# A change to a kernel

A Trainium2 kernel in Tile for eight cores. Each change is traced through the code before it is run; then its result is given, and at the end why.

## The inputs

From the reference program:

~~~python
kernel_name = 'mk_sandwich_d1_jaxref_r8_1c7572'
~~~

The reference program's inputs, by name, type and shape, before any split over the cores:

~~~text
L0_attn_hidden_states: bfloat16 [2, 1024, 128]
L0_attn_W_basis: bfloat16 [64, 128]
L0_attn_W_v: bfloat16 [128, 128]
L0_attn_b_v: bfloat16 [128]
L0_attn_W_o: bfloat16 [128, 128]
L0_attn_b_o: bfloat16 [128]
L0_ffn_gate_w: bfloat16 [64, 128]
L0_ffn_gate_bias: bfloat16 [64]
L0_ffn_Wg: bfloat16 [64, 88, 128]
L0_ffn_Wu: bfloat16 [64, 88, 128]
L0_ffn_Wd: bfloat16 [64, 128, 88]
L0_ffn_Sg: bfloat16 [176, 128]
L0_ffn_Su: bfloat16 [176, 128]
L0_ffn_Sd: bfloat16 [128, 176]
~~~

## The kernel

This version passes the check below.

~~~python
import concourse.bass as bass
from concourse import mybir
BF = mybir.dt.bfloat16
F32 = mybir.dt.float32
ACT = mybir.ActivationFunctionType
ALU = mybir.AluOpType
AX = mybir.AxisListType
NEG = -1.0e30
EPS = 1e-5
EVAC = {1, 3, 5, 8, 10, 12, 14, 16, 18}
POOL_SU = {1, 3, 5}
POOL_R = {0, 2, 4, 6, 8, 10, 12, 14, 16, 18}
def input_shard_spec():
    return {"L0_attn_hidden_states": ("core_a", None, None)}
def kernel(tc, ins, outs):
    with tc.manual_schedule():
        _body(tc, tc.nc, ins, outs[0])
def _body(tc, nc, ins, out):
    x_d = ins["L0_attn_hidden_states"][0].rearrange("(f p n) c -> p f n c", f=2, p=128)
    wg_d = ins["L0_ffn_Wg"][:, :, :].rearrange("e i h -> (e i) h")
    wu_d = ins["L0_ffn_Wu"][:, :, :].rearrange("e i h -> (e i) h")
    wd_d = ins["L0_ffn_Wd"][:, :, :]
    with (
        tc.sbuf_pool(name="const", bufs=1) as cp,
        tc.sbuf_pool(name="work", bufs=1) as wp,
        tc.sbuf_pool(name="ffn", bufs=8) as fp,
        tc.psum_pool(name="ps", bufs=1) as ps,
    ):
        def bank(k, dt=F32, name="b"):
            return ps.tile([128, 512 if dt == F32 else 1024], dt, tag=f"b{k}", name=f"{name}_{k}")
        def wt(shape, dt, name):
            return wp.tile(shape, dt, name=name)
        def ct(shape, dt, name):
            return cp.tile(shape, dt, name=name)
        x_sb = ct([128, 2, 4, 128], BF, "x_sb")
        wb = ct([64, 128], BF, "wb")
        wo = ct([128, 128], BF, "wo")
        wv = ct([128, 128], BF, "wv")
        bv = ct([128, 1], BF, "bv")
        bo = ct([1, 128], BF, "bo")
        gw = ct([64, 128], BF, "gw")
        gb = ct([1, 64], BF, "gb")
        sd = ct([128, 176], BF, "sd")
        wgT = ct([128, 5632], BF, "wgT")
        wuT = ct([128, 5632], BF, "wuT")
        wd = ct([128, 128, 44], BF, "wd")
        sgT = ct([128, 176], BF, "sgT")
        suT = ct([128, 176], BF, "suT")
        zt = ct([128, 256], BF, "zt")
        nc.gpsimd.memset(zt[:], 0.0)
        nc.sync.dma_start(out=x_sb[:, 0], in_=x_d[:, 0])
        nc.scalar.dma_start(out=x_sb[:, 1], in_=x_d[:, 1])
        nc.sync.dma_start(out=wb[:], in_=ins["L0_attn_W_basis"][:, :])
        nc.sync.dma_start(out=wo[:], in_=ins["L0_attn_W_o"][:, :])
        nc.gpsimd.dma_start(out=wv[:], in_=ins["L0_attn_W_v"][:, :])
        nc.gpsimd.dma_start(out=bv[:], in_=ins["L0_attn_b_v"][:].rearrange("(p o) -> p o", o=1))
        nc.gpsimd.dma_start(out=bo[:], in_=ins["L0_attn_b_o"][:].rearrange("(o p) -> o p", o=1))
        nc.sync.dma_start_transpose(out=wgT[:], in_=wg_d)
        nc.sync.dma_start(out=gw[:], in_=ins["L0_ffn_gate_w"][:, :])
        nc.sync.dma_start(out=gb[:], in_=ins["L0_ffn_gate_bias"][:].rearrange("(o p) -> o p", o=1))
        nc.sync.dma_start_transpose(out=wuT[:], in_=wu_d)
        nc.sync.dma_start(out=wd[0:128:2], in_=wd_d[:, :, 0:44])
        nc.sync.dma_start(out=wd[1:128:2], in_=wd_d[:, :, 44:88])
        nc.sync.dma_start(out=sd[:], in_=ins["L0_ffn_Sd"][:, :])
        nc.sync.dma_start_transpose(out=sgT[:], in_=ins["L0_ffn_Sg"][:, :])
        nc.sync.dma_start_transpose(out=suT[:], in_=ins["L0_ffn_Su"][:, :])
        j_ve = nc.vector.snap(nc.vector.partition_id() % 4)
        epst = ct([128, 1], F32, "epst")
        nc.vector.memset(epst[:], EPS)
        ones = ct([128, 128], BF, "ones")
        nc.vector.memset(ones[:], 1.0)
        halft = ct([128, 1], F32, "halft")
        nc.vector.memset(halft[:], 0.5)
        ones1 = ct([1, 128], BF, "ones1")
        nc.vector.memset(ones1[:], 1.0)
        vaug = ct([128, 8, 129], BF, "vaug")
        nc.vector.memset(vaug[:, :, 128:129], 1.0)
        scr = ct([128, 1], F32, "scr")
        nc.scalar.activation(scr[:], epst[:], ACT.Sqrt)
        m_ac = nc.scalar.snap((3 - nc.scalar.partition_id() % 4) * 128)
        ident = ct([128, 128], BF, "ident")
        nc.gpsimd.affine_select(
            out=ident[:], in_=ones[:], pattern=[[-1, 128]], compare_op=ALU.is_equal, fill=0.0,
            base=0, channel_multiplier=1,
        )
        ident32 = ct([128, 128], F32, "ident32")
        wq = ct([128, 7, 128], BF, "wq")
        wk = ct([128, 7, 128], BF, "wk")
        for t, sgn in ((wq, 1), (wk, -1)):
            for a, b, base in ((0, 4, 0), (4, 7, -1)):
                nc.gpsimd.affine_select(
                    out=t[:, a:b, :], in_=zt[:, 0:128].unsqueeze(1).to_broadcast([128, b - a, 128]),
                    pattern=[[0, b - a], [-sgn, 128]], compare_op=ALU.is_ge, fill=NEG,
                    base=base, channel_multiplier=sgn,
                )
        wq_f = wq[:].rearrange("p n q -> p (n q)")
        wk_f = wk[:].rearrange("p n q -> p (n q)")
        mq = ct([128, 512], BF, "mq")
        mk_ = ct([128, 512], BF, "mk")
        pws = [bank(0)]
        def spin(k, n=256):
            for _ in range(k):
                nc.tensor.matmul(pws[0][:, 0:n], lhsT=zt[:, 0:128], rhs=zt[:, 0:n], start=True, stop=True)
        spin(15)
        pA = bank(1)
        nc.tensor.matmul(pA[:, 0:128], lhsT=wb[:], rhs=wb[:], start=True, stop=True)
        pT = bank(2, BF)
        nc.tensor.transpose(pT[:, 0:128], wo[:], ident[:])
        A_sb = ct([128, 128], BF, "A_sb")
        woT = ct([128, 128], BF, "woT")
        spin(4)
        xn = ct([128, 8, 128], BF, "xn")
        xnT = ct([128, 8, 128], BF, "xnT")
        xqT = ct([128, 256], BF, "xqT")
        xnT_flat = xnT[:].rearrange("p b q -> p (b q)")
        st = [wt([128, 4, 6], F32, f"st{f}") for f in range(2)]
        mv = [wt([128, 4, 2], F32, f"mv{f}") for f in range(2)]
        sdv = [wt([128, 4], F32, f"sdv{f}") for f in range(2)]
        rs = [wt([128, 4], F32, f"rs{f}") for f in range(2)]
        nmr = [wt([128, 4], F32, f"nmr{f}") for f in range(2)]
        def stats(f, n):
            nc.vector.bn_stats(st[f][:, n, :], x_sb[:, f, n, :])
        def aggr(f, n):
            nc.vector.bn_aggr(mv[f][:, n, :], st[f][:, n, :])
        def root(f):
            nc.scalar.activation(sdv[f][:], mv[f][:, :, 1], ACT.Sqrt, bias=epst[:])
        def recip(f):
            nc.vector.reciprocal(rs[f][:], sdv[f][:])
        def negmean(f):
            nc.vector.scalar_tensor_tensor(nmr[f][:], mv[f][:, :, 0], -1.0, rs[f][:], ALU.mult, ALU.mult)
        def norm(f, n, eng):
            o, i = xn[:, f * 4 + n, :], x_sb[:, f, n, :]
            if eng is nc.scalar:
                nc.scalar.activation(o, i, ACT.Identity, scale=rs[f][:, n : n + 1], bias=nmr[f][:, n : n + 1])
            else:
                eng.tensor_scalar(o, i, mv[f][:, n, 0:1], rs[f][:, n : n + 1], ALU.subtract, ALU.mult)
        def turn(f, px):
            for n in range(4):
                nc.tensor.transpose(px[:, n * 128 : (n + 1) * 128], xn[:, f * 4 + n, :], ident[:])
        dst0 = xnT[:, 0:4, :].rearrange("p b c -> p (b c)")
        dst1 = xnT[:, 4:8, :].rearrange("p b c -> p (b c)")
        qT = wt([128, 256], BF, "qT")
        M_sb = ct([128, 128], BF, "M_sb")
        bbc = ct([128, 128], F32, "bbc")
        for n in range(4):
            stats(0, n)
        for n in range(4):
            aggr(0, n)
        root(0)
        stats(1, 0)
        recip(0)
        stats(1, 1)
        negmean(0)
        norm(0, 1, nc.vector)
        norm(0, 2, nc.vector)
        stats(1, 2)
        stats(1, 3)
        nc.scalar.copy(mq[:], wq_f[:, bass.ds(m_ac, 512)])
        norm(0, 0, nc.scalar)
        norm(0, 3, nc.gpsimd)
        nc.scalar.copy(woT[:], pT[:, 0:128])
        nc.scalar.copy(A_sb[:], pA[:, 0:128])
        pM = bank(4)
        nc.tensor.matmul(pM[:, 0:128], lhsT=wv[:], rhs=woT[:], start=True, stop=True)
        px0 = bank(5, BF)
        turn(0, px0)
        pSA = bank(6)
        nc.tensor.matmul(pSA[:], lhsT=ident[:], rhs=mq[:], start=True, stop=False, skip_group_check=True)
        for n in range(4):
            aggr(1, n)
        root(1)
        nc.scalar.copy(M_sb[:], pM[:, 0:128])
        nc.vector.tensor_copy(xqT[:, 0:128], px0[:, bass.ds(j_ve * 128, 128)])
        nc.scalar.copy(dst0[:], px0[:, 0:512])
        pQA = bank(3)
        nc.tensor.matmul(pQA[:, 0:128], lhsT=A_sb[:], rhs=xqT[:, 0:128], start=True, stop=True)
        recip(1)
        norm(1, 3, nc.gpsimd)
        negmean(1)
        norm(1, 1, nc.vector)
        norm(1, 2, nc.vector)
        nc.gpsimd.tensor_copy(ident32[:], ident[:])
        nc.scalar.copy(qT[:, 0:128], pQA[:, 0:128])
        norm(1, 0, nc.scalar)
        spin(3)
        def scores_t(k, grp):
            f = 0 if grp < 2 else 1
            qh = 0 if grp == 0 else 1
            pS = bank(k)
            if grp != 1:
                nc.tensor.matmul(
                    pS[:], lhsT=ident[:], rhs=mk_[:], start=True, stop=False, skip_group_check=True
                )
            for n in range(4):
                nc.tensor.matmul(
                    pS[:, n * 128 : (n + 1) * 128], lhsT=xnT[:, f * 4 + n, :], rhs=qT[:, qh * 128 : (qh + 1) * 128],
                    start=(grp == 1 and n == 0), stop=False, skip_group_check=True,
                )
            return pS
        def probs(grp, pS):
            qh = 0 if grp == 0 else 1
            nc.tensor.matmul(
                pS[:].rearrange("p (n q) -> p n q", n=4),
                lhsT=negm[:, qh : qh + 1].to_broadcast([128, 128]),
                rhs=ident[:].unsqueeze(1).to_broadcast([128, 4, 128]),
                start=False, stop=True, skip_group_check=True,
            )
        def expo(grp, pS):
            pe = wt([128, 4, 128], BF, f"pe{grp}")
            nc.scalar.activation(pe[:].rearrange("p n q -> p (n q)"), pS[:], ACT.Exp, scale=0.125)
            return pe
        def vproj(f, pV):
            for n in range(4):
                nc.tensor.matmul(
                    pV[:, n * 128 : (n + 1) * 128], lhsT=xnT[:, f * 4 + n, :], rhs=M_sb[:],
                    start=(n == 0), stop=(n == 3), skip_group_check=True,
                )
        def values(f, pV):
            nc.vector.tensor_tensor(
                vaug[:, f * 4 : f * 4 + 4, 0:128], pV[:].rearrange("p (n c) -> p n c", n=4),
                bbc[:].unsqueeze(1).to_broadcast([128, 4, 128]), ALU.add,
            )
        negm = wt([128, 2], BF, "negm")
        nc.tensor.matmul(pSA[:], lhsT=qT[:, 0:128], rhs=xnT_flat[:, 0:512], start=False, stop=True, skip_group_check=True)
        pV0 = bank(5)
        vproj(0, pV0)
        px1 = bank(1, BF)
        turn(1, px1)
        nc.vector.tensor_reduce(negm[:, 0:1], pSA[:], AX.X, ALU.max, negate=True)
        nc.vector.tensor_copy(xqT[:, 128:256], px1[:, bass.ds(j_ve * 128, 128)])
        nc.vector.tensor_copy(dst1[:], px1[:, 0:512])
        nc.scalar.copy(mk_[:], wk_f[:, bass.ds(m_ac, 512)])
        pB = bank(2)
        nc.tensor.matmul(pB[:, 0:128], lhsT=bv[:].to_broadcast([128, 128]), rhs=woT[:], start=True, stop=False)
        pSB1 = bank(3)
        nc.tensor.matmul(pSB1[:], lhsT=ident[:], rhs=mq[:], start=True, stop=False, skip_group_check=True)
        pQB = bank(7)
        nc.tensor.matmul(pQB[:, 0:128], lhsT=A_sb[:], rhs=xqT[:, 128:256], start=True, stop=True)
        nc.vector.tensor_copy(qT[:, 128:256], pQB[:, 0:128])
        nc.tensor.matmul(pB[:, 0:128], lhsT=ones1[:], rhs=bo[:], start=False, stop=True)
        nc.scalar.copy(bbc[:], pB[:, 0:128])
        nc.scalar.activation(scr[:], epst[:], ACT.Exp)
        pSB0 = bank(0)
        nc.tensor.matmul(pSB0[:], lhsT=qT[:, 128:256], rhs=xnT_flat[:, 0:512], start=True, stop=True)
        nc.tensor.matmul(pSB1[:], lhsT=qT[:, 128:256], rhs=xnT_flat[:, 512:1024], start=False, stop=True, skip_group_check=True)
        mB = wt([128, 2], F32, "mB")
        nc.vector.tensor_reduce(mB[:, 0:1], pSB0[:], AX.X, ALU.max)
        nc.vector.tensor_reduce(mB[:, 1:2], pSB1[:], AX.X, ALU.max)
        nc.vector.tensor_reduce(negm[:, 1:2], mB[:], AX.X, ALU.max, negate=True)
        pS0 = scores_t(4, 0)
        probs(0, pS0)
        pe0 = expo(0, pS0)
        values(0, pV0)
        pS1 = scores_t(2, 1)
        pS2 = scores_t(1, 2)
        pV1 = bank(6)
        vproj(1, pV1)
        values(1, pV1)
        def attend(pO, srcs, k, total):
            for pe, base in srcs:
                for n in range(4):
                    nc.tensor.matmul(
                        pO[:, 0:129], lhsT=pe[:, n, :], rhs=vaug[:, base + n, :],
                        start=(k == 0), stop=(k == total - 1),
                    )
                    k += 1
        pO = [None, None]
        probs(1, pS1)
        probs(2, pS2)
        pO[0] = bank(5, name="pO")
        attend(pO[0], [(pe0, 0)], 0, 4)
        pe1 = expo(1, pS1)
        pe2 = expo(2, pS2)
        nc.scalar.activation(scr[:], epst[:], ACT.Sqrt)
        pO[1] = bank(6, name="pO")
        attend(pO[1], [(pe1, 0)], 0, 8)
        attend(pO[1], [(pe2, 4)], 4, 8)
        SE = float(EPS ** 0.5)
        hT = ct([128, 256], BF, "hT")
        hTl = ct([128, 256], BF, "hTl")
        x1 = [wt([128, 128], F32, f"x1{b}") for b in range(2)]
        hh = [wt([128, 128], BF, f"hh{b}") for b in range(2)]
        hl = [wt([128, 128], BF, f"hl{b}") for b in range(2)]
        h32 = [wt([128, 128], F32, f"h32{b}") for b in range(2)]
        w = [wt([128, 128], F32, f"w{b}") for b in range(2)]
        cols = {}
        def col(name, b, n=1):
            if (name, b) not in cols:
                cols[name, b] = wt([128, n], F32, f"{name}{b}")
            return cols[name, b]
        xqs = [x_sb[:, b, bass.ds(j_ve, 1), :].rearrange("p o c -> p (o c)") for b in range(2)]
        def ln_a(b):
            nc.vector.tensor_scalar(col("es", b)[:], pO[b][:, 128:129], SE, 0.0, ALU.mult, ALU.add)
            nc.vector.bn_stats(col("st1", b, 6)[:], pO[b][:, 0:128])
            nc.gpsimd.tensor_tensor(col("e1", b)[:], col("es", b)[:], col("es", b)[:], ALU.mult)
            nc.vector.bn_aggr(col("mv1", b, 2)[:], col("st1", b, 6)[:])
            if b == 0:
                nc.gpsimd.tensor_tensor(col("ve1", b)[:], col("mv1", b, 2)[:, 1:2], col("e1", b)[:], ALU.add)
                nc.gpsimd.tensor_tensor(col("sd1", b)[:], col("ve1", b)[:], halft[:], ALU.pow)
            else:
                nc.scalar.activation(col("sd1", b)[:], col("mv1", b, 2)[:, 1:2], ACT.Sqrt, bias=col("e1", b)[:])
        def ln_e(b):
            if b == 1:
                nc.gpsimd.tensor_tensor(col("ve1", b)[:], col("mv1", b, 2)[:, 1:2], col("e1", b)[:], ALU.add)
            nc.gpsimd.tensor_tensor(col("e2", b)[:], col("ve1", b)[:], epst[:], ALU.mult)
        def ln_w(b):
            nc.vector.scalar_tensor_tensor(w[b][:], xqs[b], col("sd1", b)[:], pO[b][:, 0:128], ALU.mult, ALU.add)
        def ln_s(b):
            nc.vector.bn_stats(col("st2", b, 6)[:], w[b][:])
        def ln_g(b):
            nc.vector.bn_aggr(col("mv2", b, 2)[:], col("st2", b, 6)[:])
            nc.scalar.activation(col("sd2", b)[:], col("mv2", b, 2)[:, 1:2], ACT.Sqrt, bias=col("e2", b)[:])
        def ln_r(b):
            nc.vector.reciprocal(col("r2", b)[:], col("sd2", b)[:])
        def ln_h(b):
            nc.vector.tensor_scalar(
                hh[b][:], w[b][:], col("mv2", b, 2)[:, 0:1], col("r2", b)[:], ALU.subtract, ALU.mult
            )
        def resid(b):
            nc.gpsimd.tensor_scalar(
                x1[b][:], w[b][:], col("mv1", b, 2)[:, 0:1], col("r1", b)[:], ALU.subtract, ALU.mult
            )
        def route(b):
            V = nc.vector
            th, sc, sf = col("th", b, 64), col("sc", b, 64), col("sf", b, 64)
            m1, sf2, m2 = col("m1", b, 8), col("sf2", b, 64), col("m2", b, 8)
            gs, t8, gm, mk = col("gs", b, 8), col("t8", b, 8), col("gm", b, 8), col("mk", b, 64)
            v8, mr, wsel, ws = col("v8", b, 8), col("mr", b, 64), col("wsel", b, 64), col("ws", b)
            yield V.scalar_tensor_tensor(sf[:], th[:], 0.5, gbias[:], ALU.mult, ALU.add)
            nc.gpsimd.tensor_scalar(sc[:], th[:], 0.5, 0.5, ALU.mult, ALU.add)
            yield V.tensor_reduce(m1[:], sf[:].rearrange("p (g e) -> p g e", g=8), AX.X, ALU.max)
            yield V.match_replace(sf2[:], m1[:], sf[:], NEG)
            yield V.tensor_reduce(m2[:], sf2[:].rearrange("p (g e) -> p g e", g=8), AX.X, ALU.max)
            yield V.tensor_tensor(gs[:], m1[:], m2[:], ALU.add)
            yield V.max(t8[:], gs[:])
            yield V.tensor_scalar(gm[:], gs[:], t8[:, 3:4], None, ALU.is_ge)
            yield V.tensor_tensor(
                mk[:].rearrange("p (g e) -> p g e", g=8), sf[:].rearrange("p (g e) -> p g e", g=8),
                gm[:].unsqueeze(2).to_broadcast([128, 8, 8]), ALU.mult,
            )
            yield V.max(v8[:], mk[:])
            yield V.match_replace(mr[:], v8[:], mk[:], NEG)
            yield V.scalar_tensor_tensor(wsel[:], mr[:], 0.5 * NEG, sc[:], ALU.is_le, ALU.mult, accum_out=ws[:])
            yield V.tensor_scalar(ws[:], ws[:], 1e-20, None, ALU.add)
            yield V.reciprocal(ws[:], ws[:])
            rw = wt([128, 64, 2], BF, f"rw{b}")
            cols["rw", b] = rw
            yield V.tensor_scalar(
                rw[:], wsel[:].unsqueeze(2).to_broadcast([128, 64, 2]), ws[:], 2.5, ALU.mult, ALU.mult
            )
        def step(g, n=1):
            for _ in range(n):
                next(g, None)
        gbias = ct([128, 64], F32, "gbias")
        gwc = ct([64, 128], F32, "gwc")
        gwT = ct([128, 64], F32, "gwT")
        gst = wt([64, 6], F32, "gst")
        gmv = wt([64, 2], F32, "gmv")
        nc.vector.bn_stats(gst[:], gw[:])
        nc.vector.bn_aggr(gmv[:], gst[:])
        nc.vector.tensor_scalar(gwc[:], gw[:], gmv[:, 0:1], 0.5, ALU.subtract, ALU.mult)
        ln_a(0)
        ln_a(1)
        ln_e(0)
        ln_e(1)
        pG = bank(4)
        nc.tensor.matmul(pG[:, 0:64], lhsT=ones1[:], rhs=gb[:], start=True, stop=True)
        pT2 = bank(7)
        nc.tensor.transpose(pT2[:, 0:64], gwc[:], ident32[0:64, 0:64])
        nc.scalar.activation(gbias[:], pG[:, 0:64], ACT.Identity, bias=halft[:])
        nc.scalar.copy(gwT[:], pT2[:, 0:64])
        pW = bank(0)
        wT = ct([128, 256], F32, "wT")
        for b in range(2):
            ln_w(b)
            nc.tensor.transpose(pW[:, b * 128 : (b + 1) * 128], w[b][:], ident32[:])
        ln_s(0)
        ln_s(1)
        ln_g(0)
        ln_g(1)
        nc.scalar.copy(wT[:], pW[:, 0:256])
        pL = bank(1)
        for b in range(2):
            nc.tensor.matmul(
                pL[:, b * 64 : (b + 1) * 64], lhsT=wT[:, b * 128 : (b + 1) * 128], rhs=gwT[:], start=True, stop=True
            )
        for b in range(2):
            nc.vector.reciprocal(col("r1", b)[:], col("sd1", b)[:])
        nc.scalar.activation(scr[:], epst[:], ACT.Silu)
        ln_r(0)
        ln_r(1)
        ln_h(0)
        ln_h(1)
        for b in range(2):
            nc.scalar.activation(col("th", b, 64)[:], pL[:, b * 64 : (b + 1) * 64], ACT.Tanh, scale=col("r2", b)[:])
        resid(0)
        resid(1)
        pH = bank(2, BF, "pH")
        for b in range(2):
            nc.tensor.transpose(pH[:, b * 128 : (b + 1) * 128], hh[b][:], ident[:])
        nc.vector.tensor_copy(hT[:], pH[:, 0:256])
        ring = [0]
        def nxt():
            k = ring[0] % 6
            ring[0] += 1
            return k
        def gate_up(u):
            pg = bank(nxt(), name="pg")
            pu = bank(nxt(), name="pu")
            rows = (128, 128) if u < 22 else (128, 48)
            for pp, wT, sT in ((pg, wgT, sgT), (pu, wuT, suT)):
                for ci in range(2):
                    lhsT = (
                        wT[:, 2 * u + ci : 5632 : 44] if u < 22 else sT[:, ci * 128 : ci * 128 + rows[ci]]
                    )
                    nc.tensor.matmul(
                        pp[0 : rows[ci], ci * 256 : (ci + 1) * 256], lhsT=lhsT, rhs=hT[:], start=True, stop=True
                    )
            s = fp.tile([128, 512], BF, name="s")
            h0 = wt([128, 512], BF, f"h0_{u}")
            if u == 22:
                todo[u] = []
                for ci in range(2):
                    r = rows[ci]
                    sl = slice(ci * 256, (ci + 1) * 256)
                    nc.scalar.activation(s[0:r, sl], pg[0:r, sl], ACT.Silu)
                    todo[u].append((nc.vector, h0[0:r, sl], s[0:r, sl], pu[0:r, sl]))
                return h0
            nc.scalar.activation(s[:], pg[:], ACT.Silu)
            if u in EVAC:
                ub = fp.tile([128, 512], BF, name="ub")
                nc.scalar.copy(ub[:], pu[:])
                todo[u] = [(nc.gpsimd if u in POOL_SU else nc.vector, h0[:], s[:], ub[:])]
            else:
                todo[u] = [(nc.vector, h0[:], s[:], pu[:])]
            return h0
        todo = {}
        def mult(u):
            for eng, o, a, b in todo.pop(u):
                eng.tensor_tensor(o, a, b, ALU.mult)
        hids = {}
        def weigh(u):
            if u == 22:
                hids[u] = h0s[u]
                return
            hids[u] = wt([128, 512], BF, f"hid_{u}")
            eng = nc.gpsimd if u in POOL_R else nc.vector
            eng.tensor_tensor(hids[u][:], h0s[u][:], R2f, ALU.mult)
        h0s = {}
        r0 = route(0)
        r1 = route(1)
        def steps(n):
            for _ in range(n):
                step(r0)
                step(r1)
        ring[0] = 3
        h0s[0] = gate_up(0)
        steps(4)
        mult(0)
        h0s[1] = gate_up(1)
        mult(1)
        h0s[2] = gate_up(2)
        steps(4)
        mult(2)
        h0s[3] = gate_up(3)
        mult(3)
        steps(3)
        h0s[4] = gate_up(4)
        mult(4)
        h0s[5] = gate_up(5)
        mult(5)
        steps(9)
        h0s[6] = gate_up(6)
        mult(6)
        PRE = 7
        pR = bank(7)
        for b in range(2):
            nc.tensor.matmul(
                pR[:, b * 128 : (b + 1) * 128], lhsT=cols["rw", b][:].rearrange("p e f -> p (e f)"), rhs=ident[:],
                start=True, stop=True,
            )
        R2 = ct([128, 2, 256], BF, "R2")
        nc.scalar.copy(R2[:], pR[:, 0:256].unsqueeze(1).to_broadcast([128, 2, 256]))
        R2f = R2[:].rearrange("p a t -> p (a t)")
        order = [u for u in range(PRE, 15)] + [22] + [u for u in range(15, 22)]
        full = list(range(PRE)) + order
        po = []
        sdT = ct([128, 2, 128], BF, "sdT")
        def down(u, blks=(0, 1)):
            for blk in blks:
                for ci in range(2):
                    r = 128 if u < 22 or ci == 0 else 48
                    wap = wd[:, :, 2 * u + ci] if u < 22 else sdT[0:r, ci, :]
                    nc.tensor.matmul(
                        po[blk][:, 0:128],
                        lhsT=hids[u][0:r, ci * 256 + blk * 128 : ci * 256 + (blk + 1) * 128],
                        rhs=wap, start=(u == full[0] and ci == 0), stop=(u == full[-1] and ci == 1),
                    )
        nd = 0
        nw = 0
        for i, u in enumerate(order):
            if u == 12:
                pT3 = bank(nxt(), BF)
                nc.tensor.transpose(pT3[:, 0:128], sd[:, 0:128], ident[:])
                nc.tensor.transpose(pT3[0:48, 128:256], sd[:, 128:176], ident[:])
                nc.scalar.copy(sdT[:, 0, :], pT3[:, 0:128])
                nc.scalar.copy(sdT[0:48, 1, :], pT3[0:48, 128:256])
            h0s[u] = gate_up(u)
            mult(u)
            for _ in range(2):
                if nw < PRE + i:
                    weigh(full[nw])
                    nw += 1
            if i >= 3:
                if not po:
                    po.extend([bank(6, name="po"), bank(7, name="po")])
                k = 0
                while nd < nw - 2 and k < 2:
                    down(full[nd])
                    nd += 1
                    k += 1
        while nw < 23:
            weigh(full[nw])
            nw += 1
        for u in full[nd:21]:
            down(u)
        for blk in range(2):
            for u in full[21:]:
                down(u, (blk,))
        ov = out[:, :, :].rearrange("b (f p n) c -> p f b (n c)", f=2, p=128)
        nc.scalar.activation(scr[:], epst[:], ACT.Sqrt)
        pbs = [po[b][:, 0:128] for b in range(2)]
        y = [col("y", b, 128) for b in range(2)]
        mine = [ct([128, 128], BF, f"mine{b}") for b in range(2)]
        every = [ct([128, 8, 128], BF, f"every{b}") for b in range(2)]
        for b in range(2):
            nc.vector.bn_stats(col("stf", b, 6)[:], pbs[b])
            nc.vector.bn_aggr(col("mvf", b, 2)[:], col("stf", b, 6)[:])
            nc.scalar.activation(col("sdf", b)[:], col("mvf", b, 2)[:, 1:2], ACT.Sqrt, bias=epst[:])
            nc.vector.tensor_scalar(y[b][:], pbs[b], col("mvf", b, 2)[:, 0:1], None, ALU.subtract)
            nc.vector.reciprocal(col("rf", b)[:], col("sdf", b)[:])
            nc.vector.scalar_tensor_tensor(mine[b][:], y[b][:], col("rf", b)[:], x1[b][:], ALU.mult, ALU.add)
        with tc.collective(replica_groups=[list(range(8))], shared_outs=[every[0][:], every[1][:]], sems=2) as cc:
            for b in range(2):
                cc.remote_dma_broadcast_einops(every[b][:], mine[b][:], remote_sem=cc.sems[b], repeat="R p c -> S p R c")
            for b in range(2):
                cc.wait_inc(cc.sems[b], 16, acquire=[every[b][:]])
        for b in range(2):
            eng = nc.sync if b == 0 else nc.scalar
            eng.dma_start(out=ov[:, b], in_=every[b][:].rearrange("p (b n) c -> p b (n c)", b=2))
~~~

## The check

Each version is built for the chip and then run in the instruction-level simulator with its race detector on. The run must end, and the outputs must be finite and agree with the reference within bounds. A version can fail by a data race, a semaphore race, a deadlock, NaN or inf, wrong values, a read of memory that it has not written, or a refusal by the build. The simulator fills memory that was never written with NaN and refuses most reads of bytes that still belong to an earlier tile. Tile gives a tile its slot at its first write; tiles of one tag take their slots in the order in which the code first writes them, while other ready work may be reordered; a deadlock over slots is found when the kernel is built. The race detector takes semaphore waits and drains, with what follows from them, as order. Queue order serves between TensorE's matmuls and transposes, except in the row-tile case below; on another engine it does not order a compute instruction's write after an earlier compute instruction's read, whatever the distance. It also counts as data races, when nothing orders them, two engines on one PSUM bank and 32-partition quadrant, reads included; two matmuls from different row tiles of one tiling mode into one bank and quadrant; and two Pool instructions in which different Q7 cores both read or both write the same 16 partitions, the cores being counted from each operand's start partition. A wait on an engine's compute instruction covers its earlier compute instructions. Most reads of SBUF or PSUM bytes last written under another tensor's name are refused, padding included.

## Change 1, to the kernel above

~~~diff
--- before.py
+++ after.py
@@ -50,11 +50,11 @@
         nc.gpsimd.memset(zt[:], 0.0)
         nc.sync.dma_start(out=x_sb[:, 0], in_=x_d[:, 0])
         nc.scalar.dma_start(out=x_sb[:, 1], in_=x_d[:, 1])
+        nc.scalar.dma_start(out=bo[:], in_=ins["L0_attn_b_o"][:].rearrange("(o p) -> o p", o=1))
         nc.sync.dma_start(out=wb[:], in_=ins["L0_attn_W_basis"][:, :])
         nc.sync.dma_start(out=wo[:], in_=ins["L0_attn_W_o"][:, :])
         nc.gpsimd.dma_start(out=wv[:], in_=ins["L0_attn_W_v"][:, :])
         nc.gpsimd.dma_start(out=bv[:], in_=ins["L0_attn_b_v"][:].rearrange("(p o) -> p o", o=1))
-        nc.gpsimd.dma_start(out=bo[:], in_=ins["L0_attn_b_o"][:].rearrange("(o p) -> o p", o=1))
         nc.sync.dma_start_transpose(out=wgT[:], in_=wg_d)
         nc.sync.dma_start(out=gw[:], in_=ins["L0_ffn_gate_w"][:, :])
         nc.sync.dma_start(out=gb[:], in_=ins["L0_ffn_gate_bias"][:].rearrange("(o p) -> o p", o=1))
@@ -71,13 +71,15 @@
         nc.vector.memset(ones[:], 1.0)
         halft = ct([128, 1], F32, "halft")
         nc.vector.memset(halft[:], 0.5)
+        mhalf = ct([128, 1], F32, "mhalf")
+        nc.vector.memset(mhalf[:], -0.5)
         ones1 = ct([1, 128], BF, "ones1")
         nc.vector.memset(ones1[:], 1.0)
         vaug = ct([128, 8, 129], BF, "vaug")
         nc.vector.memset(vaug[:, :, 128:129], 1.0)
         scr = ct([128, 1], F32, "scr")
         nc.scalar.activation(scr[:], epst[:], ACT.Sqrt)
-        m_ac = nc.scalar.snap((3 - nc.scalar.partition_id() % 4) * 128)
+        m_pe = nc.tensor.snap((3 - nc.tensor.partition_id() % 4) * 128)
         ident = ct([128, 128], BF, "ident")
         nc.gpsimd.affine_select(
             out=ident[:], in_=ones[:], pattern=[[-1, 128]], compare_op=ALU.is_equal, fill=0.0,
@@ -86,22 +88,23 @@
         ident32 = ct([128, 128], F32, "ident32")
         wq = ct([128, 7, 128], BF, "wq")
         wk = ct([128, 7, 128], BF, "wk")
-        for t, sgn in ((wq, 1), (wk, -1)):
-            for a, b, base in ((0, 4, 0), (4, 7, -1)):
-                nc.gpsimd.affine_select(
-                    out=t[:, a:b, :], in_=zt[:, 0:128].unsqueeze(1).to_broadcast([128, b - a, 128]),
-                    pattern=[[0, b - a], [-sgn, 128]], compare_op=ALU.is_ge, fill=NEG,
-                    base=base, channel_multiplier=sgn,
-                )
-        wq_f = wq[:].rearrange("p n q -> p (n q)")
-        wk_f = wk[:].rearrange("p n q -> p (n q)")
-        mq = ct([128, 512], BF, "mq")
-        mk_ = ct([128, 512], BF, "mk")
-        pws = [bank(0)]
+        def triangle(t, sgn, part):
+            a, b, base = ((0, 4, 0), (4, 7, -1))[part]
+            nc.gpsimd.affine_select(
+                out=t[:, a:b, :], in_=zt[:, 0:128].unsqueeze(1).to_broadcast([128, b - a, 128]),
+                pattern=[[0, b - a], [-sgn, 128]], compare_op=ALU.is_ge, fill=NEG,
+                base=base, channel_multiplier=sgn,
+            )
+        triangle(wq, 1, 0)
+        triangle(wq, 1, 1)
+        triangle(wk, -1, 0)
+        mq = wq[:].rearrange("p n q -> p (n q)")[:, bass.ds(m_pe, 512)]
+        mk_ = wk[:].rearrange("p n q -> p (n q)")[:, bass.ds(m_pe, 512)]
+        pws = [bank(3)]
         def spin(k, n=256):
             for _ in range(k):
                 nc.tensor.matmul(pws[0][:, 0:n], lhsT=zt[:, 0:128], rhs=zt[:, 0:n], start=True, stop=True)
-        spin(15)
+        spin(14)
         pA = bank(1)
         nc.tensor.matmul(pA[:, 0:128], lhsT=wb[:], rhs=wb[:], start=True, stop=True)
         pT = bank(2, BF)
@@ -134,69 +137,85 @@
                 nc.scalar.activation(o, i, ACT.Identity, scale=rs[f][:, n : n + 1], bias=nmr[f][:, n : n + 1])
             else:
                 eng.tensor_scalar(o, i, mv[f][:, n, 0:1], rs[f][:, n : n + 1], ALU.subtract, ALU.mult)
-        def turn(f, px):
-            for n in range(4):
+        def turn(f, px, tiles):
+            for n in tiles:
                 nc.tensor.transpose(px[:, n * 128 : (n + 1) * 128], xn[:, f * 4 + n, :], ident[:])
         dst0 = xnT[:, 0:4, :].rearrange("p b c -> p (b c)")
         dst1 = xnT[:, 4:8, :].rearrange("p b c -> p (b c)")
         qT = wt([128, 256], BF, "qT")
         M_sb = ct([128, 128], BF, "M_sb")
         bbc = ct([128, 128], F32, "bbc")
+        brow = ct([1, 128], BF, "brow")
         for n in range(4):
             stats(0, n)
         for n in range(4):
             aggr(0, n)
         root(0)
         stats(1, 0)
+        stats(1, 1)
         recip(0)
-        stats(1, 1)
+        norm(0, 3, nc.gpsimd)
+        stats(1, 2)
         negmean(0)
-        norm(0, 1, nc.vector)
-        norm(0, 2, nc.vector)
-        stats(1, 2)
         stats(1, 3)
-        nc.scalar.copy(mq[:], wq_f[:, bass.ds(m_ac, 512)])
+        nc.scalar.copy(A_sb[:], pA[:, 0:128])
+        nc.scalar.copy(woT[:], pT[:, 0:128])
         norm(0, 0, nc.scalar)
-        norm(0, 3, nc.gpsimd)
-        nc.scalar.copy(woT[:], pT[:, 0:128])
-        nc.scalar.copy(A_sb[:], pA[:, 0:128])
         pM = bank(4)
         nc.tensor.matmul(pM[:, 0:128], lhsT=wv[:], rhs=woT[:], start=True, stop=True)
-        px0 = bank(5, BF)
-        turn(0, px0)
-        pSA = bank(6)
-        nc.tensor.matmul(pSA[:], lhsT=ident[:], rhs=mq[:], start=True, stop=False, skip_group_check=True)
+        pB = bank(2)
+        nc.tensor.matmul(pB[:, 0:128], lhsT=bv[:].to_broadcast([128, 128]), rhs=woT[:], start=True, stop=False)
+        nc.tensor.matmul(pB[:, 0:128], lhsT=ones1[:], rhs=bo[:], start=False, stop=True)
+        spin(2)
         for n in range(4):
             aggr(1, n)
         root(1)
         nc.scalar.copy(M_sb[:], pM[:, 0:128])
-        nc.vector.tensor_copy(xqT[:, 0:128], px0[:, bass.ds(j_ve * 128, 128)])
-        nc.scalar.copy(dst0[:], px0[:, 0:512])
-        pQA = bank(3)
-        nc.tensor.matmul(pQA[:, 0:128], lhsT=A_sb[:], rhs=xqT[:, 0:128], start=True, stop=True)
+        nc.scalar.copy(brow[:], pB[0:1, 0:128])
+        nc.scalar.copy(bbc[:], pB[:, 0:128])
+        norm(0, 1, nc.vector)
+        norm(0, 2, nc.vector)
+        triangle(wk, -1, 1)
+        px0 = bank(5, BF)
+        turn(0, px0, (0, 3, 1, 2))
+        pSA = bank(6)
+        nc.tensor.matmul(pSA[:], lhsT=ident[:], rhs=mq, start=True, stop=False, skip_group_check=True)
+        pSB1 = bank(3)
+        nc.tensor.matmul(pSB1[:], lhsT=ident[:], rhs=mq, start=True, stop=False, skip_group_check=True)
         recip(1)
         norm(1, 3, nc.gpsimd)
-        negmean(1)
-        norm(1, 1, nc.vector)
-        norm(1, 2, nc.vector)
         nc.gpsimd.tensor_copy(ident32[:], ident[:])
+        for n in range(3):
+            norm(1, n, nc.vector)
+        nc.scalar.copy(dst0[:], px0[:, 0:512])
+        nc.vector.tensor_copy(xqT[:, 0:128], px0[:, bass.ds(j_ve * 128, 128)])
+        px1 = bank(1, BF)
+        turn(1, px1, range(4))
+        pQA = bank(4)
+        nc.tensor.matmul(pQA[:, 0:128], lhsT=A_sb[:], rhs=xqT[:, 0:128], start=True, stop=True)
+        nc.vector.tensor_copy(xqT[:, 128:256], px1[:, bass.ds(j_ve * 128, 128)])
         nc.scalar.copy(qT[:, 0:128], pQA[:, 0:128])
-        norm(1, 0, nc.scalar)
-        spin(3)
-        def scores_t(k, grp):
+        nc.scalar.copy(dst1[:], px1[:, 0:512])
+        nc.scalar.activation(scr[:], epst[:], ACT.Exp)
+        pV0 = bank(2)
+        nc.tensor.matmul(
+            pV0[:].rearrange("p (n c) -> p n c", n=4), lhsT=ones1[:],
+            rhs=brow[:].unsqueeze(1).to_broadcast([1, 4, 128]), start=True, stop=False, skip_group_check=True,
+        )
+        pQB = bank(7)
+        nc.tensor.matmul(pQB[:, 0:128], lhsT=A_sb[:], rhs=xqT[:, 128:256], start=True, stop=True)
+        nc.vector.tensor_copy(qT[:, 128:256], pQB[:, 0:128])
+        nc.tensor.matmul(pSA[:], lhsT=qT[:, 0:128], rhs=xnT_flat[:, 0:512], start=False, stop=True, skip_group_check=True)
+        def keymask(pS):
+            nc.tensor.matmul(pS[:], lhsT=ident[:], rhs=mk_, start=True, stop=False, skip_group_check=True)
+        def scores_t(pS, grp):
             f = 0 if grp < 2 else 1
             qh = 0 if grp == 0 else 1
-            pS = bank(k)
-            if grp != 1:
-                nc.tensor.matmul(
-                    pS[:], lhsT=ident[:], rhs=mk_[:], start=True, stop=False, skip_group_check=True
-                )
             for n in range(4):
                 nc.tensor.matmul(
                     pS[:, n * 128 : (n + 1) * 128], lhsT=xnT[:, f * 4 + n, :], rhs=qT[:, qh * 128 : (qh + 1) * 128],
                     start=(grp == 1 and n == 0), stop=False, skip_group_check=True,
                 )
-            return pS
         def probs(grp, pS):
             qh = 0 if grp == 0 else 1
             nc.tensor.matmul(
@@ -213,49 +232,8 @@
             for n in range(4):
                 nc.tensor.matmul(
                     pV[:, n * 128 : (n + 1) * 128], lhsT=xnT[:, f * 4 + n, :], rhs=M_sb[:],
-                    start=(n == 0), stop=(n == 3), skip_group_check=True,
+                    start=(f == 1 and n == 0), stop=(n == 3), skip_group_check=True,
                 )
-        def values(f, pV):
-            nc.vector.tensor_tensor(
-                vaug[:, f * 4 : f * 4 + 4, 0:128], pV[:].rearrange("p (n c) -> p n c", n=4),
-                bbc[:].unsqueeze(1).to_broadcast([128, 4, 128]), ALU.add,
-            )
-        negm = wt([128, 2], BF, "negm")
-        nc.tensor.matmul(pSA[:], lhsT=qT[:, 0:128], rhs=xnT_flat[:, 0:512], start=False, stop=True, skip_group_check=True)
-        pV0 = bank(5)
-        vproj(0, pV0)
-        px1 = bank(1, BF)
-        turn(1, px1)
-        nc.vector.tensor_reduce(negm[:, 0:1], pSA[:], AX.X, ALU.max, negate=True)
-        nc.vector.tensor_copy(xqT[:, 128:256], px1[:, bass.ds(j_ve * 128, 128)])
-        nc.vector.tensor_copy(dst1[:], px1[:, 0:512])
-        nc.scalar.copy(mk_[:], wk_f[:, bass.ds(m_ac, 512)])
-        pB = bank(2)
-        nc.tensor.matmul(pB[:, 0:128], lhsT=bv[:].to_broadcast([128, 128]), rhs=woT[:], start=True, stop=False)
-        pSB1 = bank(3)
-        nc.tensor.matmul(pSB1[:], lhsT=ident[:], rhs=mq[:], start=True, stop=False, skip_group_check=True)
-        pQB = bank(7)
-        nc.tensor.matmul(pQB[:, 0:128], lhsT=A_sb[:], rhs=xqT[:, 128:256], start=True, stop=True)
-        nc.vector.tensor_copy(qT[:, 128:256], pQB[:, 0:128])
-        nc.tensor.matmul(pB[:, 0:128], lhsT=ones1[:], rhs=bo[:], start=False, stop=True)
-        nc.scalar.copy(bbc[:], pB[:, 0:128])
-        nc.scalar.activation(scr[:], epst[:], ACT.Exp)
-        pSB0 = bank(0)
-        nc.tensor.matmul(pSB0[:], lhsT=qT[:, 128:256], rhs=xnT_flat[:, 0:512], start=True, stop=True)
-        nc.tensor.matmul(pSB1[:], lhsT=qT[:, 128:256], rhs=xnT_flat[:, 512:1024], start=False, stop=True, skip_group_check=True)
-        mB = wt([128, 2], F32, "mB")
-        nc.vector.tensor_reduce(mB[:, 0:1], pSB0[:], AX.X, ALU.max)
-        nc.vector.tensor_reduce(mB[:, 1:2], pSB1[:], AX.X, ALU.max)
-        nc.vector.tensor_reduce(negm[:, 1:2], mB[:], AX.X, ALU.max, negate=True)
-        pS0 = scores_t(4, 0)
-        probs(0, pS0)
-        pe0 = expo(0, pS0)
-        values(0, pV0)
-        pS1 = scores_t(2, 1)
-        pS2 = scores_t(1, 2)
-        pV1 = bank(6)
-        vproj(1, pV1)
-        values(1, pV1)
         def attend(pO, srcs, k, total):
             for pe, base in srcs:
                 for n in range(4):
@@ -264,15 +242,39 @@
                         start=(k == 0), stop=(k == total - 1),
                     )
                     k += 1
-        pO = [None, None]
+        negm = wt([128, 2], BF, "negm")
+        mB = wt([128, 2], F32, "mB")
+        pS0, pSB0 = bank(5), bank(0)
+        keymask(pS0)
+        nc.tensor.matmul(pSB0[:], lhsT=qT[:, 128:256], rhs=xnT_flat[:, 0:512], start=True, stop=True)
+        nc.tensor.matmul(pSB1[:], lhsT=qT[:, 128:256], rhs=xnT_flat[:, 512:1024], start=False, stop=True, skip_group_check=True)
+        nc.vector.tensor_reduce(negm[:, 0:1], pSA[:], AX.X, ALU.max, negate=True)
+        nc.vector.tensor_reduce(mB[:, 0:1], pSB0[:], AX.X, ALU.max)
+        nc.vector.tensor_reduce(mB[:, 1:2], pSB1[:], AX.X, ALU.max)
+        nc.vector.tensor_reduce(negm[:, 1:2], mB[:], AX.X, ALU.max, negate=True)
+        scores_t(pS0, 0)
+        vproj(0, pV0)
+        nc.scalar.copy(vaug[:, 0:4, 0:128], pV0[:].rearrange("p (n c) -> p n c", n=4))
+        pS2 = bank(1)
+        keymask(pS2)
+        probs(0, pS0)
+        pe0 = expo(0, pS0)
+        pS1 = bank(4)
+        scores_t(pS1, 1)
+        pV1 = bank(0)
+        vproj(1, pV1)
+        nc.vector.tensor_tensor(
+            vaug[:, 4:8, 0:128], pV1[:].rearrange("p (n c) -> p n c", n=4),
+            bbc[:].unsqueeze(1).to_broadcast([128, 4, 128]), ALU.add,
+        )
         probs(1, pS1)
+        pe1 = expo(1, pS1)
+        scores_t(pS2, 2)
         probs(2, pS2)
-        pO[0] = bank(5, name="pO")
+        pe2 = expo(2, pS2)
+        nc.scalar.activation(scr[:], epst[:], ACT.Silu)
+        pO = [bank(6, name="pO"), bank(7, name="pO")]
         attend(pO[0], [(pe0, 0)], 0, 4)
-        pe1 = expo(1, pS1)
-        pe2 = expo(2, pS2)
-        nc.scalar.activation(scr[:], epst[:], ACT.Sqrt)
-        pO[1] = bank(6, name="pO")
         attend(pO[1], [(pe1, 0)], 0, 8)
         attend(pO[1], [(pe2, 4)], 4, 8)
         SE = float(EPS ** 0.5)
@@ -290,28 +292,27 @@
             return cols[name, b]
         xqs = [x_sb[:, b, bass.ds(j_ve, 1), :].rearrange("p o c -> p (o c)") for b in range(2)]
         def ln_a(b):
-            nc.vector.tensor_scalar(col("es", b)[:], pO[b][:, 128:129], SE, 0.0, ALU.mult, ALU.add)
+            s = pO[b][:, 128:129]
             nc.vector.bn_stats(col("st1", b, 6)[:], pO[b][:, 0:128])
-            nc.gpsimd.tensor_tensor(col("e1", b)[:], col("es", b)[:], col("es", b)[:], ALU.mult)
+            nc.vector.tensor_scalar(col("es", b)[:], s, SE, None, ALU.mult)
             nc.vector.bn_aggr(col("mv1", b, 2)[:], col("st1", b, 6)[:])
-            if b == 0:
-                nc.gpsimd.tensor_tensor(col("ve1", b)[:], col("mv1", b, 2)[:, 1:2], col("e1", b)[:], ALU.add)
-                nc.gpsimd.tensor_tensor(col("sd1", b)[:], col("ve1", b)[:], halft[:], ALU.pow)
-            else:
-                nc.scalar.activation(col("sd1", b)[:], col("mv1", b, 2)[:, 1:2], ACT.Sqrt, bias=col("e1", b)[:])
-        def ln_e(b):
-            if b == 1:
-                nc.gpsimd.tensor_tensor(col("ve1", b)[:], col("mv1", b, 2)[:, 1:2], col("e1", b)[:], ALU.add)
-            nc.gpsimd.tensor_tensor(col("e2", b)[:], col("ve1", b)[:], epst[:], ALU.mult)
+            nc.vector.scalar_tensor_tensor(
+                col("ve1", b)[:], col("es", b)[:], col("es", b)[:], col("mv1", b, 2)[:, 1:2], ALU.mult, ALU.add
+            )
+            nc.gpsimd.tensor_tensor(col("sd1", b)[:], col("ve1", b)[:], halft[:], ALU.pow)
         def ln_w(b):
             nc.vector.scalar_tensor_tensor(w[b][:], xqs[b], col("sd1", b)[:], pO[b][:, 0:128], ALU.mult, ALU.add)
         def ln_s(b):
             nc.vector.bn_stats(col("st2", b, 6)[:], w[b][:])
         def ln_g(b):
             nc.vector.bn_aggr(col("mv2", b, 2)[:], col("st2", b, 6)[:])
-            nc.scalar.activation(col("sd2", b)[:], col("mv2", b, 2)[:, 1:2], ACT.Sqrt, bias=col("e2", b)[:])
-        def ln_r(b):
-            nc.vector.reciprocal(col("r2", b)[:], col("sd2", b)[:])
+        def ln_v(b):
+            nc.vector.scalar_tensor_tensor(
+                col("ve2", b)[:], col("ve1", b)[:], EPS, col("mv2", b, 2)[:, 1:2], ALU.mult, ALU.add
+            )
+            nc.gpsimd.tensor_tensor(col("r2", b)[:], col("ve2", b)[:], mhalf[:], ALU.pow)
+        def ln_r1(b):
+            nc.vector.reciprocal(col("r1", b)[:], col("sd1", b)[:])
         def ln_h(b):
             nc.vector.tensor_scalar(
                 hh[b][:], w[b][:], col("mv2", b, 2)[:, 0:1], col("r2", b)[:], ALU.subtract, ALU.mult
@@ -361,43 +362,56 @@
         nc.vector.tensor_scalar(gwc[:], gw[:], gmv[:, 0:1], 0.5, ALU.subtract, ALU.mult)
         ln_a(0)
         ln_a(1)
-        ln_e(0)
-        ln_e(1)
+        r0 = route(0)
+        r1 = route(1)
         pG = bank(4)
         nc.tensor.matmul(pG[:, 0:64], lhsT=ones1[:], rhs=gb[:], start=True, stop=True)
-        pT2 = bank(7)
+        pT2 = bank(5)
         nc.tensor.transpose(pT2[:, 0:64], gwc[:], ident32[0:64, 0:64])
         nc.scalar.activation(gbias[:], pG[:, 0:64], ACT.Identity, bias=halft[:])
         nc.scalar.copy(gwT[:], pT2[:, 0:64])
-        pW = bank(0)
-        wT = ct([128, 256], F32, "wT")
-        for b in range(2):
-            ln_w(b)
-            nc.tensor.transpose(pW[:, b * 128 : (b + 1) * 128], w[b][:], ident32[:])
+        wT = ct([128, 2, 128], F32, "wT")
+        pW = [bank(0), bank(4)]
+        pL = [bank(1), bank(5)]
+        pH = bank(2, BF, "pH")
+        def turn_w(b):
+            nc.tensor.transpose(pW[b][:, 0:128], w[b][:], ident32[:])
+            nc.scalar.copy(wT[:, b, :], pW[b][:, 0:128])
+        def logits(b):
+            nc.tensor.matmul(pL[b][:, 0:64], lhsT=wT[:, b, :], rhs=gwT[:], start=True, stop=True)
+        def tanh(b):
+            nc.scalar.activation(col("th", b, 64)[:], pL[b][:, 0:64], ACT.Tanh, scale=col("r2", b)[:])
+        def turn_h(b):
+            nc.tensor.transpose(pH[:, b * 128 : (b + 1) * 128], hh[b][:], ident[:])
+        pws[0] = bank(3)
+        spin(6)
+        ln_w(0)
+        turn_w(0)
         ln_s(0)
+        ln_r1(0)
+        ln_g(0)
+        spin(3)
+        logits(0)
+        ln_w(1)
+        ln_v(0)
+        turn_w(1)
         ln_s(1)
-        ln_g(0)
+        ln_r1(1)
         ln_g(1)
-        nc.scalar.copy(wT[:], pW[:, 0:256])
-        pL = bank(1)
-        for b in range(2):
-            nc.tensor.matmul(
-                pL[:, b * 64 : (b + 1) * 64], lhsT=wT[:, b * 128 : (b + 1) * 128], rhs=gwT[:], start=True, stop=True
-            )
-        for b in range(2):
-            nc.vector.reciprocal(col("r1", b)[:], col("sd1", b)[:])
-        nc.scalar.activation(scr[:], epst[:], ACT.Silu)
-        ln_r(0)
-        ln_r(1)
+        ln_v(1)
+        spin(2)
+        logits(1)
+        spin(2)
         ln_h(0)
+        turn_h(0)
+        tanh(0)
+        step(r0, 2)
         ln_h(1)
-        for b in range(2):
-            nc.scalar.activation(col("th", b, 64)[:], pL[:, b * 64 : (b + 1) * 64], ACT.Tanh, scale=col("r2", b)[:])
+        tanh(1)
+        step(r0, 1)
+        turn_h(1)
         resid(0)
         resid(1)
-        pH = bank(2, BF, "pH")
-        for b in range(2):
-            nc.tensor.transpose(pH[:, b * 128 : (b + 1) * 128], hh[b][:], ident[:])
         nc.vector.tensor_copy(hT[:], pH[:, 0:256])
         ring = [0]
         def nxt():
@@ -447,8 +461,6 @@
             eng = nc.gpsimd if u in POOL_R else nc.vector
             eng.tensor_tensor(hids[u][:], h0s[u][:], R2f, ALU.mult)
         h0s = {}
-        r0 = route(0)
-        r1 = route(1)
         def steps(n):
             for _ in range(n):
                 step(r0)
@@ -472,7 +484,9 @@
         steps(9)
         h0s[6] = gate_up(6)
         mult(6)
-        PRE = 7
+        h0s[7] = gate_up(7)
+        mult(7)
+        PRE = 8
         pR = bank(7)
         for b in range(2):
             nc.tensor.matmul(
~~~

### Trace

1. Hunks, in order.
   - The `bo` load moves to the scalar queue.
   - `mhalf` is added; `m_ac` becomes `m_pe`, snapped on the tensor engine.
   - The mask triangles become `triangle`. `mq` and `mk_` become register-offset views of `wq`/`wk`. The spin tile moves from bank 0 to bank 3.
   - The norms, transposes, `pB`, `brow`, `bbc`, `pSB1` and `pQA` are reordered over banks 1 to 7.
   - The bias enters `pV0` through a K=1 matmul; `values` goes, and `vproj` loses its f=0 start.
   - Scores use banks 5, 4, 1, values banks 2 and 0, and `pO` banks 6 and 7.
   - LayerNorm uses Pool `pow`. `pW` and `pL` split into two banks each.
   - Route steps start earlier. `gate_up(7)` moves ahead and `PRE` is 8.

2. `bo`: a plain DMA from ACT into one [1,128] tile. Its only reader, `rhs=bo[:]` in `pB`, is traced later, so a tracked dependency orders it. The HWDGE path is allowed for plain copies.

3. Masks: `m_pe` is (3 - id%4)*128, so 0 to 384, and 384+512 = 896 = 7*128, inside `wq`. Is every column written before it is read? `triangle(wq,1,0)` and `triangle(wq,1,1)` cover 0:4 and 4:7 before `mq` is read by `pSA`. For `wk`, part 0 is early and `triangle(wk, -1, 1)` stands before `keymask(pS0)`. Both halves precede the first `mk_` read. The register is snapped on the engine that consumes it, and the operand is a moving one of 128x512 bf16 with unit step.

4. Bank 3: the spin tile takes spin 14, 4 and 2, all before `pSB1` is first written. `pSB1` is last read by the reduce into `mB[:, 1:2]`. Then `pws[0] = bank(3)` serves spins 6, 3, 2, 2, all before `gate_up(0)` takes bank 3 with `ring[0] = 3`. No earlier tile is touched after its successor's first write.

5. Other banks, same question.
   - Bank 0: `pSB0` (read into `mB`), `pV1` (read into `vaug`), `pW[0]`.
   - Bank 1: `pA` (copied to `A_sb`), `px1` (last read `dst1`), `pS2` (keymask after that copy), `pL[0]`.
   - Bank 2: `pT`, `pB` (read by `brow`, `bbc`), `pV0`, `pH`.
   - Bank 4: `pM`, `pQA`, `pS1`, `pG`, `pW[1]`.
   - Bank 5: `px0`, `pS0`, `pT2`, `pL[1]`.
   - Bank 6: `pSA`, `pO[0]`, `po`. Bank 7: `pQB`, `pO[1]`, `pR`, `po`.

   In each the last reader is traced before the next tile's first write. `pL[1]` is obtained after `pT2` and written after it, in tag order. Every wait therefore points backwards in the program, which rules out a slot cycle.

6. Two readers on one bank: `px0` is read by ACT (`dst0`) then DVE (`xqT`); `px1` by DVE then ACT. The Trainium skill's PSUM page counts read against read as a collision. Each pair is inside one tile, where same-bank accesses of two engines are serialized. `pB` has two ACT readers. `pO` is now read only by DVE.

7. Does `pV0` accumulate rightly? The K=1 matmul with `start=True` covers all 512 columns with `brow`, setting every bit. `vproj(0, pV0)` has start False for f=0 and so adds onto it. By the Trainium skill's PSUM page, a matmul without `first_mm` adds where the bit is set. `brow` comes from row 0 of `pB`; all rows of `pB` are equal because `bv` and `ones1` are broadcast over M. For f=1, n=0 clears the bank, n=1..3 overwrite cleared columns, and `bbc` is added on DVE. `brow` is bf16, a small rounding in a bf16 value path. K=1 and K=128 use different tile sizes, so they are not two row tiles of one mode; both are TensorE in queue order.

8. Scores: `pSA` and `pSB1` are opened by masks and closed by the score matmuls after `qT` and `xnT` are written. `pS0` and `pS2` get `keymask` first; `pS1` starts at n=0. `negm` has both columns written before `probs(0, pS0)`. `attend` runs after `pe0`, `pe1`, `pe2` and both `vaug` halves; column 128 still holds the memset ones.

9. Norms: `norm(0, 3, nc.gpsimd)` follows `recip(0)`; `norm(0, 0, nc.scalar)` follows `negmean(0)`. With `negmean(1)` removed, does anything read `nmr[1]`? All four f=1 norms now use the subtract/mult form, which reads `mv` and `rs` only. `turn(0, px0, (0, 3, 1, 2))` fills all four column blocks.

10. LayerNorm algebra: `ve1` = es*es + var, `sd1` = ve1^0.5, as before. `ve2` = ve1*EPS + var2, `r2` = ve2^-0.5, equal to the old reciprocal of a square root. `mhalf` is memset to -0.5. Pool operands are all SBUF. `e1`, `e2` and `sd2` have no remaining reader, and `r1` is written by `ln_r1` before `resid`. `tensor_scalar` with one op and `None` is a form already used by `gm`.

11. Route: `step(r0, 2)` comes after `tanh(0)`, so `th` and `gbias` are written. There are 14 yields. `r0` receives 3+4+4+3+9 = 23 steps and `r1` 20, so both reach `rw` before `pR`. `r0 = route(0)` executes nothing at creation.

12. FFN: ring pairs for u=0..7 are (3,4),(5,0),(1,2),(3,4),(5,0),(1,2),(3,4),(5,0). `pL[1]` in bank 5 is read by `tanh(1)` before u=1. `order` is 8..14, 22, 15..21, 15 entries, and `full` has 23. `weigh` at i=0 does 0 and 1; at i=6 `nw` is 14, at i=7 it is 15, at i=14 it is 22, always below PRE+i+1, so each `h0s` exists. `nd` is 2 at i=3, 10 at i=7, 20 at i=14. Then `full[20:21]` and the last two follow. Unit 22 sits at index 15, weighed after i=7, and `sdT` is made at i=4. Each `s` and `ub` slot is freed by the `mult` right after its `gate_up`.

13. Space: `mq` and `mk_` free 2 KiB per partition, and `brow` and `mhalf` take far less. The column tiles change by a few bytes.

14. Nothing found fails. The riskiest new access is the register-offset `rhs=mk_` on TensorE, closed by `triangle(wk, -1, 1)` ahead of `keymask` and the 896 bound; next is the `pV0` accumulation, closed by `start=(f == 1 and n == 0)`. A pass is expected.

Verdict before the run: it passes the check (chance of passing: 83 in 100).

### Result

The version passed the check.

## Why change 1 passed

A near version deadlocked:

~~~text
concourse.bass_interp.DeadlockException: Deadlock detected!
Tile b_3_260 (needed by I-261, InstMatmult from kernel.py::184) is waiting for a slot of tag 'b3' of pool 'ps' (bufs=1); all of that tag's slots are held by b_3_172.
If the tiles on a line above must be live at the same time, raise bufs= for their tag or give some of them another tag.
Core 0, ins I-271, InstMatmult from kernel.py::142 deadlocked waiting for instruction I-261, InstMatmult from kernel.py::184 to start in instruction I-271
Core 0, ins I-272, InstMatmult from kernel.py::142 deadlocked waiting for instruction I-271, InstMatmult from kernel.py::142 to start in instruction I-272
[cut]
~~~

From that version to this one:

~~~diff
--- before.py
+++ after.py
@@ -384,4 +384,5 @@
         def turn_h(b):
             nc.tensor.transpose(pH[:, b * 128 : (b + 1) * 128], hh[b][:], ident[:])
+        pws[0] = bank(3)
         spin(6)
         ln_w(0)
~~~

The place most likely to break is bank 3, used three times before `gate_up` under tag `b3` in a pool with one slot per tag: the early warm-up tile `pws = [bank(3)]`, then `pSB1 = bank(3)`, then the warm-up matmuls before and between the LayerNorm transposes. What keeps it right is `pws[0] = bank(3)` just ahead of `spin(6)`. The late spins then write a third tile, so the first is finished after the early `spin(2)`, before the mask matmul into `pSB1`.

Without that line `spin` still writes the first tile through `pws[0]`. That tile cannot be released until the last late spin, which TensorE is to run after `pSB1`'s first matmul, while that matmul needs the slot. The message says so: `b_3_260`, needed by I-261, waits for tag `b3`, "all of that tag's slots are held by b_3_172". By the line numbers of the diff, line 184 is the mask matmul into `pSB1` and line 142 the transpose in `turn`, so these are `pSB1` and the first spin tile, the only earlier tile of that tag; I-271 and I-272 then queue behind I-261. The one differing line removes the cycle.

The deciding rule is in the message (`bufs=1`, slots held) and in the check's statement that a tile takes its slot at its first write. In the kernel before the change `spin` ended with `spin(3)`, ahead of bank 0's next tile `pSB0`. Tile found the deadlock while building, so no program existed.

On a chip. No chip run of this version is shown, and a pass in the simulator leaves that open.

The trace in hindsight. The forecast was right. Step 4 decided it: spins of 14, 4 and 2 before `pSB1`, then `pws[0] = bank(3)` for 6, 3, 2 and 2, recounted and correct. Step 5 extends the same test to the other banks and concludes that no slot cycle is possible. The result settles the doubts over the register-offset mask operands, the `pV0` accumulation and the reads of `px0` and `px1` by two engines, as far as the simulator and its race detector go. The last step ranks `mk_` and `pV0` as the riskiest accesses; the near run shows that the reuse of bank 3, closed in step 4, hung on a single line.

To carry over: when, under `tc.manual_schedule()`, a helper writes on one engine through a stored tile of a one-slot tag and its later calls move past that engine's first write of another tile of that tag, check that the stored tile is replaced by a new one before those calls; otherwise the old tile stays live across the other tile's first write.
